# A change to a kernel

A Trainium2 kernel in raw Bass. Each change is traced through the code before it is run; then its result is given, and at the end why.

## The inputs

From the reference program:

~~~python
kernel_name = 'mk_decoder_postln_d2_seqx_r8_80f535'
~~~

The reference program's inputs, by name, type and shape:

~~~text
x: float32 [16, 256, 128]
ctx_768: float32 [16, 64, 96]
L0_attn_norm_w: float32 [128]
L0_attn_norm_b: float32 [128]
L0_attn_in_proj_w: float32 [128, 512]
L0_attn_conv_w: float32 [256, 1, 4]
L0_attn_conv_b: float32 [256]
L0_attn_x_proj_w: float32 [256, 288]
L0_attn_dt_proj_w: float32 [256, 256]
L0_attn_dt_proj_b: float32 [256]
L0_attn_A_log: float32 [256, 16]
L0_attn_D_param: float32 [256]
L0_attn_out_proj_w: float32 [256, 128]
L0_xattn_w_q: float32 [128, 1024]
L0_xattn_w_kv: float32 [96, 2048]
L0_xattn_w_out: float32 [1024, 128]
L0_xattn_b_out: float32 [128]
L0_ffn_switch_w: float32 [128, 8]
L0_ffn_switch_b: float32 [8]
L0_ffn_w1: float32 [8, 128, 512]
L0_ffn_b1: float32 [8, 512]
L0_ffn_w2: float32 [8, 512, 128]
L0_ffn_b2: float32 [8, 128]
L1_attn_WQ_w: float32 [128, 128]
L1_attn_WQ_b: float32 [128]
L1_attn_WK_w: float32 [128, 128]
L1_attn_WK_b: float32 [128]
L1_attn_WV_w: float32 [128, 128]
L1_attn_WV_b: float32 [128]
L1_attn_Wo_w: float32 [128, 128]
L1_attn_Wo_b: float32 [128]
L1_xattn_ln1_g: float32 [128]
L1_xattn_ln1_b: float32 [128]
L1_xattn_ln2_g: float32 [96]
L1_xattn_ln2_b: float32 [96]
L1_xattn_Wq: float32 [128, 128]
L1_xattn_bq: float32 [128]
L1_xattn_Wk: float32 [96, 128]
L1_xattn_bk: float32 [128]
L1_xattn_Wv: float32 [96, 128]
L1_xattn_bv: float32 [128]
L1_xattn_Wo: float32 [128, 128]
L1_xattn_bo: float32 [128]
L1_ffn_w_gate: float32 [512, 128]
L1_ffn_w_up: float32 [512, 128]
L1_ffn_w_down: float32 [128, 512]
~~~

## The kernel

This version passes the check below. Parts that the changes do not touch are left out, as marked.

~~~python
import numpy as np
import concourse.bass as bass
from concourse import mybir
from concourse.alu_op_type import AluOpType as ALU
from contextlib import ExitStack
import itertools
F32 = mybir.dt.float32
BF16 = mybir.dt.bfloat16
ACT = mybir.ActivationFunctionType
AX = mybir.AxisListType
P = 128
B, T, D = 16, 256, 128
NTILE = B * T // P
# ... lines 14 to 25 left out
    def sb(self, name, shape, dt=F32):
        return self.ctx.enter_context(self.nc.sbuf_tensor(f"{self.name}_{name}", shape, dt))
# ... lines 28 to 38 left out
    def __init__(self, stage, name, names, ahead=0):
        self.sem, self.names, self.next, self.ahead = stage.sem(name), list(names), 0, ahead
# ... lines 41 to 45 left out
    def at(self, name, u):
        return (u + self.ahead) * len(self.names) + self.names.index(name) + 1
# ... lines 48 to 85 left out
def layer_norm_stats(dve, u, src, stats, mv, own):
# ... lines 87 to 94 left out
    wait(dve, own, "aggr", u)
    dve.tensor_scalar_add(mv[:, :, 1], mv[:, :, 1], EPS).then_inc(own.sem, own.step("var"))
def layer_norm_out(dve, u, src, mv, rstd, out, own, pool_s, name, stored=None):
# ... lines 98 to 102 left out
    i.then_inc(own.sem, own.step(name))
def power_of_var(pool, u, rstd, mv, half_neg, dve_s, own):
    wait(pool, dve_s, "var", u)
    pool.tensor_tensor(rstd[:], mv[:, :, 1], half_neg[:].broadcast_to(list(rstd.shape)),
                       ALU.pow).then_inc(own.sem, own.step("rstd"))
# ... lines 108 to 111 left out
def mamba_stage(nc, x_in, x_out, w):
    DI, DS, DC = 256, 16, 4
    H = DI // P
    UB = 2
    N = UB * T
    NT = N // P
    U = B // UB
    Q = DS // 2
    SL = H * Q
    SLOTS = U * SL
# ... lines 122 to 127 left out
    with Stage(nc, "mb") as s:
# ... lines 129 to 180 left out
        B_done, dA_done, dBx_done, h_done = s.sem("B_done"), s.sem("dA_done"), s.sem("dBx_done"), s.sem("h_done")
        g_done, y_done = s.sem("g_done"), s.sem("y_done")
# ... lines 183 to 206 left out
        def ahead(eng, sem, n):
            if n > 0:
                eng.wait_ge(sem, n)
# ... lines 210 to 214 left out
        def _(sp):
# ... lines 216 to 242 left out
            sp.wait_ge(st, 16 * U)
        @block.tensor
        def _(pe):
# ... lines 246 to 261 left out
            def add_up(S):
# ... lines 263 to 268 left out
                pe.wait_ge(g_done, S + 1)
# ... lines 270 to 272 left out
            def turn(v):
# ... lines 274 to 345 left out
        def _(sc):
# ... lines 347 to 355 left out
            def decay_rates():
# ... lines 357 to 359 left out
                A(a_neg[:], a_neg[:], ACT.Copy, scale=-1.0).then_inc(w_ev, 1)
                sc.wait_ge(w_ev, H + 2)
            def decay(S):
# ... lines 363 to 366 left out
                for e in range(2):
                    a = A(dA[S % R][:, e, :, 1:], dl[j][:, :, 1:], ACT.Exp,
                          scale=a_neg[:, j, 2 * i + e:2 * i + e + 1])
                a.then_inc(dA_done, 1)
            def norm(v):
                sc.wait_ge(xnT_mm, v + 1)
                A(xnT[:, :, DC - 1:], wk[:].rearrange("p (b t) -> p b t", b=UB), ACT.Identity,
                  bias=norm_wb[:, 1:2], scale=norm_wb[:, 0:1]).then_inc(xnT_done, 1)
# ... lines 375 to 397 left out
            def log(v, j):
                n = 4 * (H * v + j)
                sc.wait_ge(soft_own, n + 1)
                A(sp_t[j][:], sp_t[j][:], ACT.Exp, scale=-1.0).then_inc(soft_own, 1)
# ... lines 402 to 447 left out
        def _(dve):
# ... lines 449 to 462 left out
            own = [0]
            def then(i):
                own[0] += 1
                i.then_inc(dve_own, 1)
                dve.wait_ge(dve_own, own[0])
# ... lines 468 to 474 left out
            def scan(S):
# ... lines 476 to 478 left out
                V.tensor_tensor_scan(h[S % R][:].rearrange("p e n -> p (e n)"),
                                     dA[S % R][:].rearrange("p e b t -> p (e b t)"),
                                     dBx[S % RP][:].rearrange("p e n -> p (e n)"), 0.0,
                                     ALU.mult, ALU.add).then_inc(h_done, 1)
            def gate(u, j):
                dve.wait_ge(y_done, u * SL + Q * (j + 1))
                ahead(dve, out_mm, u - 1)
                V.tensor_tensor(yg[u % 2][:, j, :], yps[:], xz[u % 2][:, H + j, :], ALU.mult).then_inc(gate_done, 1)
            def residual(w_):
                dve.wait_ge(out_mm, w_ + 1)
                ahead(dve, xo_done, w_)
                V.scalar_tensor_tensor(r[:].rearrange("p t d -> p (t d)"), xt[w_ % XR][:].rearrange("p t d -> p (t d)"),
                                       2.0, wk[:], ALU.mult, ALU.add).then_inc(r_done, 1)
# ... lines 492 to 523 left out
        def _(pool):
            G = nc.gpsimd
            pool.wait_ge(setup, 1)
            def inverse_std(mv, rstd, shift, own, n, done):
                G.tensor_scalar(rstd[:], mv[:, :, 1], EPS, None, ALU.add).then_inc(own, 1)
                pool.wait_ge(own, 3 * n + 1)
                G.tensor_tensor(rstd[:], rstd[:], half_neg[:].broadcast_to([P, NT]), ALU.pow).then_inc(own, 1)
                pool.wait_ge(own, 3 * n + 2)
                G.tensor_tensor(shift[:], mv[:, :, 0], rstd[:], ALU.mult).then_inc(own, 1)
                pool.wait_ge(own, 3 * n + 3)
                G.tensor_scalar(shift[:], shift[:], -1.0, None, ALU.mult).then_inc(done, 1)
            def times_c(S):
# ... lines 536 to 538 left out
                pool.wait_ge(h_done, S + 1)
                ahead(pool, y_done, S - R + 1)
                G.tensor_tensor(g[S % R][:], h[S % R][:], crep[:, 2 * i:2 * i + 2, :], ALU.mult).then_inc(g_done, 1)
# ... lines 542 to 553 left out
            def small(v, j):
# ... lines 555 to 558 left out
                G.tensor_tensor(sp_v[j][:], sp_v[j][:], sp_l[j][:], ALU.add).then_inc(sp_own, 1)
            def delta(v, j):
                pool.wait_ge(sp_own, 2 * (H * v + j) + 2)
                ahead(pool, dA_done, (v - 1) * SL + Q * (j + 1))
                G.tensor_tensor(dl[j][:].rearrange("p b t -> p (b t)"), sp_v[j][:], sp_r[j][:],
                                ALU.add).then_inc(dl_done, 1)
# ... lines 565 to 595 left out
def xattn0_stage(nc, x_in, x, w):
    NH, DH, DC, S = 16, 64, 96, 64
# ... lines 598 to 600 left out
    U, I = B, NTILE
# ... lines 602 to 605 left out
    with Stage(nc, "xa") as s:
# ... lines 607 to 619 left out
        xb = [s.sb(f"xb{k}", [P, NT, D]) for k in range(4)]
# ... lines 621 to 645 left out
        s_mm, max_done, sub_done, exp_done, sum_done = (s.sem("s_mm"), s.sem("max_done"), s.sem("sub_done"),
# ... lines 647 to 661 left out
        def _(sp):
# ... lines 663 to 675 left out
            sp.wait_ge(xo_done, U)
        @block.tensor
        def _(pe):
# ... lines 679 to 711 left out
            def scores(i):
# ... lines 713 to 715 left out
                if u >= U // 2:
                    pe.wait_ge(k1_ev, NH)
# ... lines 718 to 733 left out
            def values(n, turned):
# ... lines 735 to 776 left out
        def _(sc):
# ... lines 778 to 810 left out
            def exp(i):
                sc.wait_ge(sub_done, i + 1)
                A(e[i % ER][:], e[i % ER][:], ACT.Exp, scale=SCALE).then_inc(exp_done, 1)
            def normalise(u):
                k = u % 2
                sc.wait_ge(shift_done, u + 1)
                for t in range(NT):
                    a = A(x[:, NT * u + t, 0:D], r[k][:, t, :], ACT.Identity, bias=shift[k][:, t:t + 1],
                          scale=rstd[k][:, t:t + 1])
# ... lines 820 to 839 left out
        def _(dve):
# ... lines 841 to 853 left out
            def soften(i):
                k = i % 2
                dve.wait_ge(s_mm, i + 1)
                src = sps[k][:].rearrange("p c (h s) -> p (c h) s", s=S)
                V.tensor_reduce(mx[k][:], src, axis=AX.X, op=ALU.max).then_inc(max_done, 1)
                dve.wait_ge(max_done, i + 1)
                past(dve, pT_mm, i - ER + 1)
                V.tensor_tensor(e[i % ER][:], src, mx[k][:].unsqueeze(2).broadcast_to([P, NH, S]),
                                ALU.subtract).then_inc(sub_done, 1)
            def total(i):
                dve.wait_ge(exp_done, i + 1)
                V.tensor_reduce(sm[:], e[i % ER][:], axis=AX.X, op=ALU.add).then_inc(sum_done, 1)
# ... lines 866 to 868 left out
            def residual(u):
# ... lines 870 to 873 left out
                V.tensor_tensor(r[k][:], xb[u % 4][:], ops[:, 0:T].rearrange("p (t d) -> p t d", t=NT),
                                ALU.add).then_inc(r_done, 1)
# ... lines 876 to 891 left out
        def _(pool):
# ... lines 893 to 895 left out
            def add_bias(u):
                pool.wait_ge(x_ld[u % XR], 16 * (u // XR + 1))
                past(pool, r_done, u - 3)
                G.tensor_tensor(xb[u % 4][:], xt[u % XR][:], bias[:].unsqueeze(1).broadcast_to([P, NT, D]),
                                ALU.add).then_inc(xb_done, 1)
            def weights(i):
# ... lines 902 to 904 left out
            def inverse_std(u):
# ... lines 906 to 908 left out
                G.tensor_scalar(rstd[k][:], mv[k][:, :, 1], EPS, None, ALU.add).then_inc(std_own, 1)
# ... lines 910 to 923 left out
class Ahead:
    DC, S = 96, 64
    CT = B * S // P
    F = 512
    ROUND = 1.5 * 2.0 ** 23
    def __init__(self, nc, s):
        DC, S, CT, F = self.DC, self.S, self.CT, self.F
# ... lines 931 to 945 left out
    def scratch(self, s, w):
        DC, S, CT, F = self.DC, self.S, self.CT, self.F
# ... lines 948 to 978 left out
        S, pe_s, act_s, cT, vT = self.S, self.pe_s, self.act_s, self.cT, self.vT
# ... lines 980 to 988 left out
        for name, mat, prior in (("k", self.wk, "cT"), ("v", self.wv, "k")):
# ... lines 990 to 1000 left out
        half = [slice(0, 512), slice(512, 1024)]
# ... lines 1002 to 1014 left out
    def scalar(self, sc, banks):
        A, pe_s, act_s = self.nc.scalar.activation, self.pe_s, self.act_s
        for c in range(2):
            wait(sc, pe_s, f"cT{c}", 0)
            A(self.cT[:, 512 * c:512 * (c + 1)], banks[c][0:self.DC, :], ACT.Identity, bias=self.g2b2[:, 1:2],
              scale=self.g2b2[:, 0:1]).then_inc(act_s.sem, act_s.step(f"cT{c}"))
# ... lines 1021 to 1031 left out
        for c in range(2):
            sc.wait_ge(self.k_mm, c + 2)
            A(self.kraw[:, 512 * c:512 * (c + 1)], banks[1 - c][:], ACT.Identity,
              scale=self.g1b1[:, 0:1]).then_inc(self.k_ev, 1)
# ... lines 1036 to 1038 left out
    def vector(self, dve, banks):
        V, dve_w, wmean, wf, wtmp = self.nc.vector, self.dve_w, self.wmean, self.wf, self.wtmp
        def then(name, i):
            i.then_inc(dve_w.sem, dve_w.step(name))
            wait(dve, dve_w, name, 0)
# ... lines 1044 to 1053 left out
        for a in range(3):
            V.tensor_scalar(wtmp[:, a, :], wf[:, a, :], self.wscale[:, a:a + 1], self.ROUND, ALU.mult,
                            ALU.add).then_inc(dve_w.sem, dve_w.step(f"a{a}"))
# ... lines 1057 to 1060 left out
        wait(dve, dve_w, "b2", 0)
        for a in range(3):
            V.tensor_scalar_max(self.wt[:, a, :], wtmp[:, a, :], -1.0).then_inc(dve_w.sem, dve_w.step(f"c{a}"))
    def vector_keys(self, dve, banks):
        V = self.nc.vector
        dve.wait_ge(self.k_ev, 1)
        V.tensor_scalar(self.cvb[:], self.ones[:], self.cv[:, 0:1], None, ALU.mult).then_inc(self.k_dve, 1)
        for c in range(2):
# ... lines 1069 to 1071 left out
            V.scalar_tensor_tensor(self.kk[:, half], banks[1 - c][:], -1.0 / P, self.kraw[:, half], ALU.mult,
                                   ALU.add).then_inc(self.k_dve, 1)
    def gpsimd(self, pool, half_neg):
        power_of_var(pool, 0, self.crstd, self.cmv, half_neg, self.dve_s, self.pool_s)
def switch_stage(nc, x, x_out, w, w_ahead, ahead):
    E, F = 8, 512
    FC = F // P
    NT = 4
    U = NTILE // NT
    SLOTS = NTILE + E
# ... lines 1082 to 1088 left out
    with Stage(nc, "ff") as s:
# ... lines 1090 to 1097 left out
        index = s.sb("index", [P, SLOTS])
        ids = s.sb("ids", [P, NTILE])
        pad = s.sb("pad", [P, SLOTS])
        w1 = s.sb("w1", [P, E, F])
        w2 = s.sb("w2", [P, E, F])
        w1t = [[s.sb(f"w1t{k}{t}", [P, F]) for t in range(2)] for k in range(2)]
        b1 = s.sb("b1", [P, FC, E])
        b2 = s.sb("b2", [P, E, D])
# ... lines 1106 to 1126 left out
        expert = s.sb("expert", [P, SLOTS], mybir.dt.int32)
# ... lines 1128 to 1134 left out
        xb = [s.sb(f"xb{k}", [P, 2, D]) for k in range(2)]
# ... lines 1136 to 1148 left out
        xs_ld = [s.sem(f"xs_ld{g}") for g in range(SLOTS // GROUP)]
# ... lines 1150 to 1152 left out
        rank_mm, exp_done, own = s.sem("rank_mm"), s.sem("exp_done"), s.sem("own")
        xsT_mm, xsT_done, h_mm, hb_done, g_done = (s.sem("xsT_mm"), s.sem("xsT_done"), s.sem("h_mm"),
                                                   s.sem("hb_done"), s.sem("g_done"))
# ... lines 1156 to 1167 left out
        def at(name):
            return chain.index(name) + 1
# ... lines 1170 to 1189 left out
        def _(pe):
# ... lines 1191 to 1196 left out
            def turn(u):
# ... lines 1198 to 1208 left out
            for u in range(U + 2):
                if u < U:
                    turn(u)
                if u >= 2:
                    logits(u - 2)
            pe.wait_ge(own, at("one"))
            chosen = one[:].rearrange("p t e -> p (t e)")
# ... lines 1216 to 1226 stand in the diff
                for t in range(2):
                    m = pe.transpose(xps[u % 2][:, t * P:(t + 1) * P], xs[:, 2 * u + t, 0:D], ident[:])
                m.then_inc(xsT_mm, 1)
            def hidden(u):
                pe.wait_ge(xsT_done, u + 1)
                for t in range(2):
# ... lines 1233 to 1235 left out
                    for c in range(FC):
                        m = pe.matmul(hps[n % HR][:, c, :],
                                      w1t[u % 2][t][:, c * P:(c + 1) * P],
# ... lines 1239 to 1250 stand in the diff
                if v < SU:
                    turn_sorted(v)
                if 1 <= v <= SU:
                    hidden(v - 1)
# ... lines 1255 to 1257 left out
        def _(sc):
            A = nc.scalar.activation
            for u in range(0, U, 2):
                sc.wait_ge(xT_mm, u + 1)
# ... lines 1262 to 1276 stand in the diff
                sc.wait_ge(xsT_mm, u + 1)
                ahead_of(sc, h_mm, 2 * (u - 1))
                A(xsT[u % 2][:], xps[u % 2][:, 0:2 * P], ACT.Copy).then_inc(xsT_done, 1)
            def hidden(u):
                for t in range(2):
                    sc.wait_ge(hb_done, 2 * u + t + 1)
                    ahead_of(sc, y_mm, u - 1)
                    A(g[u % 2][t][:], hb[u % 2][t][:], ACT.Gelu_apprx_tanh).then_inc(g_done, 1)
            def normalise(u):
# ... lines 1286 to 1288 left out
                for t in range(2):
                    i = A(xo[k][:, t, :], r[k][:, t, :], ACT.Identity, bias=shift[k][:, t:t + 1],
                          scale=rstd[k][:, t:t + 1])
# ... lines 1292 to 1302 left out
        def _(dve):
# ... lines 1304 to 1315 left out
            def done(name, i):
                i.then_inc(own, 1)
                dve.wait_ge(own, at(name))
            dve.wait_ge(r_ld, 16 * len(router))
            dve.wait_ge(lg_mm, U)
# ... lines 1321 to 1344 left out
            done("before", V.tensor_tensor(upto[:], upto[:], tot[:], ALU.subtract))
# ... lines 1346 to 1348 left out
            done("own", V.tensor_tensor(place[:], place[:], one[:], ALU.mult))
            done("placef", V.tensor_reduce(placef[:], place[:], axis=AX.X, op=ALU.add))
            done("slot", V.tensor_copy(slot[:], placef[:]))
            done("ended", V.tensor_tensor(ended[:], over_tiles(ends, SLOTS),
                                          index[:].unsqueeze(2).broadcast_to([P, SLOTS, E]), ALU.is_le))
            done("expf", V.tensor_reduce(expf[:], ended[:], axis=AX.X, op=ALU.add))
            done("last", V.tensor_scalar(expf[:], expf[:], float(E - 1), None, ALU.min))
            done("expert", V.tensor_copy(expert[:], expf[:]))
            ahead.vector(dve, xps)
            dve.wait_ge(f_ld, 16 * len(experts))
            done("chosen", V.tensor_tensor(ended[:], expf[:].unsqueeze(2).broadcast_to([P, SLOTS, E]),
                                           index[:, 0:E].unsqueeze(1).broadcast_to([P, SLOTS, E]), ALU.is_equal))
# ... lines 1361 to 1367 stand in the diff
                V.tensor_copy(to[:, i * GROUP:(i + 1) * GROUP], xs[:, i * GROUP:(i + 1) * GROUP, ID]).then_inc(to_done, 1)
            def hidden(u):
                for t in range(2):
                    n = 2 * u + t
                    dve.wait_ge(h_mm, n + 1)
                    ahead_of(dve, g_done, n - 3)
# ... lines 1374 to 1382 stand in the diff
                k = u % RING
                dve.wait_ge(y_mm, u + 1)
                dve.wait_ge(xb_done, u + 1)
                ahead_of(dve, xo_done, u - RING + 1)
                for t in range(2):
                    i = V.scalar_tensor_tensor(r[k][:, t, :], yps[u % 2][:, t * D:(t + 1) * D],
                                               xs[:, 2 * u + t, PM:PM + 1], xb[u % 2][:, t, :], ALU.mult, ALU.add)
# ... lines 1390 to 1417 left out
        def _(pool):
# ... lines 1419 to 1424 left out
            pool.wait_ge(own, at("slot"))
# ... lines 1426 to 1448 left out
def joint_stage(nc, x_in, x_out, w, wl, ready):
    NH, DK, NT, U = 16, 8, T // P, B
    PAIRS, QUADS = NH // 2, NH // 4
    SL = 64
    NPR = 6 * DK
    VS = 32
    MR, XR, XBR, VR, KR = 2, 3, 6, 5, 3
    UB, F, ROUND, S = 2, ready.F, ready.ROUND, ready.S
    wt, wmean, kk, c0, vo = ready.wt, ready.wmean, ready.kk, ready.c0, ready.vo
    TT, TU, FH = UB * NT, U // UB, F // 2
# ... lines 1459 to 1462 left out
    with Stage(nc, "sa") as s:
# ... lines 1464 to 1475 left out
        xb = [s.sb(f"xb{k}", [P, NT, D]) for k in range(XBR)]
# ... lines 1477 to 1521 left out
        gu = s.sb("gu", [P, TT, 2])
        gs = s.sb("gs", [P, TT])
# ... lines 1524 to 1530 stand in the diff
        hs = s.sb("hs", [P, TT])
        hqT = s.sb("hqT", [P, TT, F], BF16)
# ... lines 1533 to 1538 left out
        mps = [s.ps(f"mps{k}", [P, 512]) for k in range(MR)]
# ... lines 1540 to 1543 left out
        tb = s.ps("tb", [P, 512])
# ... lines 1545 to 1551 left out
        M_mm, max_done, neg_own, neg_done = s.sem("M_mm"), s.sem("max_done"), s.sem("neg_own"), s.sem("neg_done")
# ... lines 1553 to 1566 left out
        gu_mm, g_done, h_done, hsc_done = s.sem("gu_mm"), s.sem("g_done"), s.sem("h_done"), s.sem("hsc_done")
# ... lines 1568 to 1571 left out
        block = s.block()
        loads = [(bo_l, wl["bo"]), (ident, w["ident"]), (wqkv, w["wqkv"]), (bqkv, w["bqkv"]), (rcos, w["rcos"]), (rsin, w["rsin"]),
                 (identb, w["identb"]), (mask_q, w["mask_q"]), (mask_k, w["mask_k"]), (woT, w["woT"]), (bo, w["bo"])]
# ... lines 1575 to 1583 stand in the diff
        def ahead(eng, sem, n):
            if n > 0:
                eng.wait_ge(sem, n)
        def on(u):
            return 0 <= u < U
# ... lines 1589 to 1592 left out
        def bank_free(pe, uses, name, u):
            at = [use[0] for use in uses].index(name)
            turns = (u - uses[at][1]) * len(uses) + at
            for t in range(turns - 1, turns - 4 * len(uses), -1):
                _, lead, emptied, per, k = uses[t % len(uses)]
                before = t // len(uses) + lead
                if on(before):
                    pe.wait_ge(emptied, per * before + k)
                    return
        def due(i, c, at):
            u, rest = divmod(PAIRS * (i + 2) + c - BASE - at, PERIOD)
# ... lines 1604 to 1614 stand in the diff
        def _(sp):
            for k in range(XR):
                sp.dma_start(xt[k][:], x_in[k]).then_inc(x_ld[k], 16)
# ... lines 1618 to 1624 stand in the diff
                    sp.wait_ge(xb_done, i + 3)
                    sp.wait_ge(xT_mm, i + 3)
                    sp.dma_start(xt[(i + 2) % XR][:], x_in[i + 2 + XR]).then_inc(x_ld[(i + 2) % XR], 16)
            sp.wait_ge(st, 16 * TU)
        @block.tensor
        def _(pe):
            pe.wait_ge(w_ld, LOADED)
            pe.wait_ge(setup, 1)
            def turn(src, half, bank, swap):
# ... lines 1634 to 1656 left out
            def scores(u, a):
# ... lines 1658 to 1670 left out
            def values(u, q):
# ... lines 1672 to 1674 left out
                pe.wait_ge(exp_done, NH * u + 4 * q + 4)
# ... lines 1676 to 1688 left out
            def turn_maxed(u, half):
                pe.wait_ge(neg_done, u + 1)
                bank_free(pe, (uses_b, uses_a)[half], f"qm{half}", u)
                turn(qs[u % 2], half, (bb, ba)[half], True).then_inc(qm_mm, 1)
# ... lines 1693 to 1697 left out
            def turn_keys(u, half):
                pe.wait_ge(ks_done, u + 1)
                bank_free(pe, (uses_a, uses_b)[half], f"kT{half}", u)
                turn(ks, half, (ba, bb)[half], True).then_inc(kT_mm, 1)
# ... lines 1702 to 1707 left out
            def turn_queries(u, half):
                pe.wait_ge(qs_done, u + 1)
                bank_free(pe, (uses_a, uses_b)[half], f"qT{half}", u)
                turn(qs[u % 2], half, (ba, bb)[half], False).then_inc(qT_mm, 1)
# ... lines 1712 to 1723 left out
            def turn_tokens(u):
                tail_bank(pe, u, "tokens", 0)
                pe.wait_ge(xo_done, UB * u + UB)
                for t in range(TT):
                    m = pe.transpose(tb[:, t * P:(t + 1) * P], x4[u % 2][:, t, :], ident[:])
                m.then_inc(yT_mm, 1)
            def context_scores(u):
                tail_bank(pe, u, "scores", 0)
                pe.wait_ge(yT_ev, u + 1)
                for t in range(TT):
                    keys = (UB * u + t // NT) * S
                    m = pe.matmul(tb[:, t * S:(t + 1) * S], yT[:, t * P:(t + 1) * P], kk[:, keys:keys + S],
                                  start=True, stop=True)
                m.then_inc(t_mm, 1)
# ... lines 1738 to 1743 left out
            def context_values(u):
                tail_bank(pe, u, "values", 0)
                pe.wait_ge(eT_ev, u + 1)
                for t in range(TT):
                    m = pe.matmul(tb[:, t * D:(t + 1) * D], eT[:, t * P:(t + 1) * P], vo[:, UB * u + t // NT, :],
                                  start=True, stop=True)
                m.then_inc(o_mm, 1)
            def turn_rounded(u):
                tail_bank(pe, u, "rounded", 0)
                pe.wait_ge(xr_done, u + 1)
                for t in range(TT):
                    m = pe.transpose(tb[:, t * P:(t + 1) * P], xr[:, t, :], ident[:])
                m.then_inc(xqT_mm, 1)
            def gate_up(u, n):
# ... lines 1758 to 1765 stand in the diff
                tail_bank(pe, u, "hidden", t)
                pe.wait_ge(hr_done, TT * u + t + 1)
                for k in range(FC):
                    m = pe.transpose(tb[:, k * P:(k + 1) * P], hh[:, t, k * P:(k + 1) * P], ident[:])
                m.then_inc(hT_mm, 1)
            def down(u):
                tail_bank(pe, u, "down", 0)
                pe.wait_ge(hT_ev, TT * u + TT)
                for t in range(TT):
                    for k in range(FC):
                        m = pe.matmul(tb[:, t * D:(t + 1) * D], hqT[:, t, k * P:(k + 1) * P],
                                      wt[:, 2, k * P:(k + 1) * P], start=(k == 0), stop=(k == FC - 1))
                m.then_inc(down_mm, 1)
            for i, c in STEPS:
                if on(i):
                    maxima(i, c)
# ... lines 1782 to 1793 stand in the diff
                        values(uv, q)
                if c == 0 and on(i + 2):
# ... lines 1796 to 1805 left out
                    turn_queries(i + 1, c - 5)
                if c == 6 and on(i - 2):
# ... lines 1808 to 1830 stand in the diff
            def weights(u, h):
                sc.wait_ge(S_mm, PAIRS * u + h // 2 + 1)
# ... lines 1833 to 1855 left out
            def normalise(u):
# ... lines 1857 to 1862 left out
                for t in range(NT):
                    a = A(x4[unit % 2][:, at + t, :], r[:, t, :], ACT.Identity, bias=shift[:, t:t + 1],
                          scale=rstd[:, t:t + 1])
                a.then_inc(xo_done, 1)
            def take_tokens(u):
                sc.wait_ge(yT_mm, u + 1)
                ahead(sc, t_mm, u)
                A(yT[:], tb[:], ACT.Copy).then_inc(yT_ev, 1)
            def soft_exp(u):
                sc.wait_ge(sub_done, u + 1)
                A(e[:], e[:], ACT.Exp, scale=SOFT).then_inc(e_done, 1)
            def take_weights(u):
                sc.wait_ge(eT_mm, u + 1)
                ahead(sc, o_mm, u)
                A(eT[:], tb[0:S, :], ACT.Copy).then_inc(eT_ev, 1)
            def norm5(u):
                sc.wait_ge(shift5_done, u + 1)
                ahead(sc, r7_done, u - 1)
                for t in range(TT):
                    a = A(x5[u % 2][:, t, :], r5[:, t, :], ACT.Identity, bias=shift5[:, t:t + 1],
                          scale=rstd5[:, t:t + 1])
                a.then_inc(x5_done, 1)
            def take_rounded(u):
                sc.wait_ge(xqT_mm, u + 1)
                ahead(sc, gu_mm, per_unit["gate"] * u)
                A(xqT[:], tb[:], ACT.Identity, bias=neg_round[:, 0:1]).then_inc(xqT_ev, 1)
            def gate(u, n):
# ... lines 1890 to 1896 stand in the diff
                  scale=hsc[:, t:t + 1]).then_inc(hr_done, 1)
            def take_hidden(u, t):
                sc.wait_ge(hT_mm, TT * u + t + 1)
                ahead(sc, down_mm, u)
                A(hqT[:, t, :], tb[:], ACT.Identity, bias=neg_round[:, 0:1]).then_inc(hT_ev, 1)
            def norm7(u):
                sc.wait_ge(shift7_done, u + 1)
                ahead(sc, st, 16 * u)
                for t in range(TT):
# ... lines 1906 to 1920 stand in the diff
                    take_hidden(u, 3)
# ... lines 1922 to 1927 stand in the diff
                    take_hidden(u, 0)
                for u in due(i, c, 24):
# ... lines 1930 to 1936 stand in the diff
                if c == 1 and on(i - 1):
                    take_maxed(i - 1, 0), take_maxed(i - 1, 1)
# ... lines 1939 to 1943 left out
                    take_values(i - 2, 1)
                if c in (5, 6) and on(i + 1):
# ... lines 1946 to 1955 stand in the diff
            V.memset(half_neg[:], -0.5)
            V.memset(neg_round[:], -ROUND)
# ... lines 1958 to 1971 left out
            def top_of(u, h):
# ... lines 1973 to 1975 left out
                V.tensor_reduce(mx[:, h, :], mps[(NH * u + h) % MR][:, 0:3 * P].rearrange("p (b k) -> p b k", k=P),
                                axis=AX.X, op=ALU.max).then_inc(max_done, 1)
            def negate(u):
                n = 5 * u
                dve.wait_ge(max_done, NH * (u + 1))
# ... lines 1981 to 1988 left out
                V.tensor_tensor(top, top, into(0), ALU.add).then_inc(neg_own, 1)
# ... lines 1990 to 1992 left out
                V.tensor_tensor(top, top, into(1), ALU.add).then_inc(neg_own, 1)
                dve.wait_ge(neg_own, n + 5)
                V.tensor_scalar(into(2), top, -1.0, None, ALU.mult).then_inc(neg_done, 1)
            def bias(u, t):
# ... lines 1997 to 1999 left out
                V.tensor_tensor(qkv[:, t, :], (bb, ba)[t][:, 0:3 * D], bqkv[:], ALU.add).then_inc(qkv_ev, 1)
# ... lines 2001 to 2012 left out
            def residual(u):
# ... lines 2014 to 2016 left out
                V.tensor_tensor(r[:], xb[u % XBR][:], bb[:, 0:T].rearrange("p (t d) -> p t d", t=NT),
                                ALU.add).then_inc(r_done, 1)
# ... lines 2019 to 2029 left out
            def then(i):
                i.then_inc(tail_own, 1)
                dve.wait_ge(tail_own, next(count))
# ... lines 2033 to 2042 left out
            def soften(u):
                dve.wait_ge(t_mm, u + 1)
                dve.wait_ge(irstd_done, u + 1)
                ahead(dve, eT_mm, u)
                for t in range(TT):
                    keys = (UB * u + t // NT) * S
                    i = V.scalar_tensor_tensor(e[:, t, :], tb[:, t * S:(t + 1) * S], irstd[:, t:t + 1],
                                               c0[:, keys:keys + S], ALU.mult, ALU.add)
                i.then_inc(scaled, 1)
                dve.wait_ge(scaled, u + 1)
                then(V.tensor_reduce(emx[:], e[:], axis=AX.X, op=ALU.max))
                V.tensor_tensor(e[:], e[:], emx[:].unsqueeze(2).broadcast_to([P, TT, S]),
                                ALU.subtract).then_inc(sub_done, 1)
# ... lines 2056 to 2060 left out
            def residual5(u):
# ... lines 2062 to 2064 left out
                V.tensor_tensor(r5[:], yb[:], tb[:].rearrange("p (t d) -> p t d", t=TT), ALU.add).then_inc(r5_done, 1)
# ... lines 2066 to 2077 left out
            def scale_x(u):
                dve.wait_ge(x5_done, u + 1)
                then(V.tensor_reduce(am[:], x5[u % 2][:], axis=AX.X, op=ALU.max, apply_absolute_value=True))
                then(V.tensor_scalar(am[:], am[:], 1e-5, 1.0 / 127.0, ALU.max, ALU.mult))
                ahead(dve, xr_done, u)
                V.reciprocal(scx[:], am[:]).then_inc(scx_done, 1)
                ahead(dve, g_done, per_unit["gate"] * u)
                then(V.tensor_tensor(gu[:], am[:].unsqueeze(2).broadcast_to([P, TT, 2]),
                                     hw[:].unsqueeze(1).broadcast_to([P, TT, 2]), ALU.mult))
                then(V.tensor_tensor(gs[:], gu[:, :, 0], gu[:, :, 1], ALU.mult))
            def gated(u, n):
# ... lines 2089 to 2098 stand in the diff
                dve.wait_ge(h_done, m + 1)
                i = V.tensor_reduce(ham[:, t:t + 1], hh[:, t, :], axis=AX.X, op=ALU.max, apply_absolute_value=True)
                if t < TT - 1:
                    return
                then(i)
                then(V.tensor_scalar(ham[:], ham[:], 1e-5, 1.0 / 127.0, ALU.max, ALU.mult))
                V.reciprocal(hsc[:], ham[:]).then_inc(hsc_done, 1)
                then(V.tensor_scalar(hs[:], ham[:], wmean[:, 2:3], None, ALU.mult))
            def residual7(u):
                dve.wait_ge(down_mm, u + 1)
                ahead(dve, out_done, u)
                for t in range(TT):
                    i = V.scalar_tensor_tensor(r7[:, t, :], tb[:, t * D:(t + 1) * D], hs[:, t:t + 1], x5[u % 2][:, t, :],
                                               ALU.mult, ALU.add)
                i.then_inc(r7_done, 1)
                dve.wait_ge(r7_done, u + 1)
                for t in range(TT):
                    i = V.bn_stats(stats7[:, t, :], r7[:, t, :])
                then(i)
                for t in range(TT):
                    i = V.bn_aggr(mv7[:, t, :], stats7[:, t, :])
                then(i)
                V.tensor_scalar_add(mv7[:, :, 1], mv7[:, :, 1], EPS).then_inc(var7, 1)
# ... lines 2122 to 2125 left out
            for i, c in STEPS:
# ... lines 2127 to 2137 left out
                    take_keys(i + 1, c - 3)
                if c in (4, 5) and on(i - 2):
# ... lines 2140 to 2148 stand in the diff
                for u in due(i, c, 7):
                    shifted5(u)
# ... lines 2151 to 2161 stand in the diff
            G = nc.gpsimd
            pool.wait_ge(setup, 1)
# ... lines 2164 to 2168 left out
            def part(a, qk, count=1):
                a = a[:, qk].rearrange("p t h d -> p (t h) d").unsqueeze(2)
                return a if count == 1 else a.broadcast_to([P, NT * NH, count, DK])
# ... lines 2172 to 2199 left out
            def rope(u):
# ... lines 2201 to 2218 left out
                G.tensor_tensor(ra[:], ra[:], rb[:], ALU.add).then_inc(rope_done, 1)
            def add_bias(u):
                pool.wait_ge(x_ld[u % XR], 16 * (u // XR + 1))
                ahead(pool, r_done, u - XBR + 1)
                G.tensor_tensor(xb[u % XBR][:], xt[u % XR][:], bo[:].unsqueeze(1).broadcast_to([P, NT, D]),
                                ALU.add).then_inc(xb_done, 1)
            def inverse_std(u):
# ... lines 2226 to 2228 left out
                G.tensor_scalar(rstd[:], mv[:, :, 1], EPS, None, ALU.add).then_inc(std_own, 1)
# ... lines 2230 to 2247 left out
            def bias_tokens(u):
                pool.wait_ge(xo_done, UB * u + UB)
                ahead(pool, r5_done, u)
                G.tensor_tensor(yb[:], x4[u % 2][:], bo_l[:].unsqueeze(1).broadcast_to([P, TT, D]),
                                ALU.add).then_inc(yb_done, 1)
# ... lines 2253 to 2255 left out
            def grow_x(u):
                pool.wait_ge(scx_done, u + 1)
                ahead(pool, xqT_mm, u)
                for t in range(TT):
                    i = G.tensor_scalar(xr[:, t, :], x5[u % 2][:, t, :], scx[:, t:t + 1], ROUND, ALU.mult, ALU.add)
                i.then_inc(xr_done, 1)
# ... lines 2262 to 2274 stand in the diff
                if c == 1 and on(i + 1):
                    parts_q(i + 1)
# ... lines 2277 to 2323 left out
def switch_layout(i):
# ... lines 2325 to 2327 left out
    return {
# ... lines 2329 to 2339 left out
        "b2": np.tile(p["b2"], (P, 1, 1)),
    }
def attn_layout(i):
    p = {k[8:]: v for k, v in i.items() if k.startswith("L1_attn_")}
    dk, half = 8, 4
# ... lines 2345 to 2347 left out
    scale = np.float32(1.0 / np.sqrt(np.float32(dk)))
# ... lines 2349 to 2368 left out
def quant_layout(i):
    down = i["L1_ffn_w_down"].T.reshape(4, P, D).transpose(1, 0, 2).reshape(P, 512)
# ... lines 2371 to 2378 left out
def decoder(nc, x, weights, out):
# ... lines 2380 to 2383 left out
    with Stage(nc, "ah") as s:
        tokens = s.sb("tokens", [P, NTILE, 132])
        xattn0_stage(nc, first, tokens, weights["xa"])
        ahead = Ahead(nc, s)
        switch_stage(nc, tokens, routed, weights["ff"], weights["tl"], ahead)
        joint_stage(nc, rows, out, weights["sa"], weights["tl"], ahead)
def kernel(**inputs):
# ... lines 2391 to 2401 left out
    weights = {name: {**shared, **{k: dram(f"{name}_w_{k}", a) for k, a in layout(inputs).items()}}
# ... lines 2403 to 2407 left out
~~~

## The check

Each version is built for the chip and then run in the instruction-level simulator with its race detector on. The run must end, and the outputs must be finite and agree with the reference within bounds. A version can fail by a data race, a semaphore race, a deadlock, NaN or inf, wrong values, a read of memory that it has not written, or a refusal by the build. The simulator fills memory that was never written with NaN and refuses most reads of bytes that still belong to an earlier tile.

## Change 1, to the kernel above

~~~diff
--- before.py
+++ after.py
@@ -1216,11 +1216,9 @@
             for n in range(2):
                 m = pe.matmul(lps[:, n * NTILE * E:(n + 1) * NTILE * E], earlier[:, n, :], chosen, start=True, stop=True)
             m.then_inc(rank_mm, 1)
-            pe.wait_ge(own, at("expert"))
-            expert_of = [pe.value_load(expert[0:1, n:n + 1], min_val=0, max_val=E - 1) for n in range(SLOTS // 2)]
             ahead.tensor(pe, ident, xps)
             pe.wait_ge(f_ld, 16 * len(experts))
-            expert_of += [pe.value_load(expert[0:1, n:n + 1], min_val=0, max_val=E - 1) for n in range(SLOTS // 2, SLOTS)]
+            pe.wait_ge(own, at("expert"))
             def turn_sorted(u):
                 pe.wait_ge(xs_ld[2 * u // GROUP], 16)
                 ahead_of(pe, xsT_done, u - 1)
@@ -1239,12 +1237,13 @@
                                       xsT[u % 2][:, t * P:(t + 1) * P], start=True, stop=True)
                     m.then_inc(h_mm, 1)
             def outward(u):
+                ex = [pe.value_load(expert[0:1, 2 * u + t:2 * u + t + 1], min_val=0, max_val=E - 1) for t in range(2)]
                 ahead_of(pe, r_done, u - 1)
                 for t in range(2):
                     pe.wait_ge(g_done, 2 * u + t + 1)
                     for c in range(FC):
                         m = pe.matmul(yps[u % 2][:, t * D:(t + 1) * D], g[u % 2][t][:, c, :],
-                                      w2[:, bass.ds(expert_of[2 * u + t], 1), c * D:(c + 1) * D].rearrange("p a d -> p (a d)"),
+                                      w2[:, bass.ds(ex[t], 1), c * D:(c + 1) * D].rearrange("p a d -> p (a d)"),
                                       start=(c == 0), stop=(c == FC - 1))
                 m.then_inc(y_mm, 1)
             for v in range(SU + 2):
@@ -1262,15 +1261,14 @@
                 A(xT[u][:], turned[u % XB], ACT.Copy).then_inc(xT_act, 1)
             sc.wait_ge(own, at("sub"))
             A(df[:], df[:], ACT.Exp).then_inc(exp_done, 1)
-            sc.wait_ge(own, at("expert"))
-            expert_of = [sc.value_load(expert[0:1, n:n + 1], min_val=0, max_val=E - 1) for n in range(SLOTS // 2)]
             ahead.scalar(sc, xps)
             sc.wait_ge(f_ld, 16 * len(experts))
-            expert_of += [sc.value_load(expert[0:1, n:n + 1], min_val=0, max_val=E - 1) for n in range(SLOTS // 2, SLOTS)]
+            sc.wait_ge(own, at("expert"))
             def first_weights(u):
+                ex = [sc.value_load(expert[0:1, 2 * u + t:2 * u + t + 1], min_val=0, max_val=E - 1) for t in range(2)]
                 for t in range(2):
                     ahead_of(sc, h_mm, 2 * u + t - 3)
-                    A(w1t[u % 2][t][:], w1[:, bass.ds(expert_of[2 * u + t], 1), :].rearrange("p a f -> p (a f)"),
+                    A(w1t[u % 2][t][:], w1[:, bass.ds(ex[t], 1), :].rearrange("p a f -> p (a f)"),
                       ACT.Copy).then_inc(w1t_done, 1)
             first_weights(0)
             def turn_sorted(u):
@@ -1361,7 +1359,6 @@
             done("b1p", V.tensor_tensor(b1p[:], ended[:].unsqueeze(2).broadcast_to([P, SLOTS, FC, E]),
                                         b1[:].unsqueeze(1).broadcast_to([P, SLOTS, FC, E]), ALU.mult))
             done("b1s", V.tensor_reduce(b1s[:], b1p[:], axis=AX.X, op=ALU.add))
-            expert_of = [dve.value_load(expert[0:1, n:n + 1], min_val=0, max_val=E - 1) for n in range(SLOTS)]
             ahead.vector_keys(dve, xps)
             def targets(i):
                 dve.wait_ge(xs_ld[i], 16)
@@ -1374,9 +1371,10 @@
                     V.tensor_tensor(hb[u % 2][t][:], hps[n % HR][:], b1s[:, n, :].unsqueeze(2).broadcast_to([P, FC, P]),
                                     ALU.add).then_inc(hb_done, 1)
             def residual(u):
+                ex = [dve.value_load(expert[0:1, 2 * u + t:2 * u + t + 1], min_val=0, max_val=E - 1) for t in range(2)]
                 for t in range(2):
                     n = 2 * u + t
-                    i = V.scalar_tensor_tensor(xb[u % 2][:, t, :], b2[:, bass.ds(expert_of[2 * u + t], 1), :].rearrange("p a d -> p (a d)"),
+                    i = V.scalar_tensor_tensor(xb[u % 2][:, t, :], b2[:, bass.ds(ex[t], 1), :].rearrange("p a d -> p (a d)"),
                                                xs[:, n, PM:PM + 1], xs[:, n, 0:D], ALU.mult, ALU.add)
                 i.then_inc(xb_done, 1)
             def outward(u):
@@ -1524,7 +1522,7 @@
         xr = s.sb("xr", [P, TT, D])
         xqT = s.sb("xqT", [P, N], BF16)
         gt = [s.sb(f"gt{k}", [P, FH]) for k in range(2)]
-        gg = s.sb("gg", [P, FH])
+        gg = [s.sb(f"gg{k}", [P, FH]) for k in range(2)]
         hh = s.sb("hh", [P, TT, F])
         ham = s.sb("ham", [P, TT])
         hsc = s.sb("hsc", [P, TT])
@@ -1575,9 +1573,9 @@
         LOADED = 16 * len(loads)
         STEPS = [(i, c) for i in range(-2, U + 8) for c in range(PAIRS)]
         GATES = (11, 12, 13, 14, 15, 18, 19, 20)
-        MID = {5: ("weights", 0), 23: ("hidden", 0), 24: ("hidden", 2)}
-        END = {0: ("tokens", 0), 1: ("scores", 0), 5: ("values", 0), 10: ("rounded", 0), 23: ("hidden", 1),
-               24: ("hidden", 3), 25: ("down", 0), **{at: ("gate", n) for n, at in enumerate(GATES)}}
+        MID = {0: ("tokens", 0), 1: ("scores", 0), 5: ("weights", 0), 23: ("hidden", 0), 24: ("hidden", 2),
+               25: ("down", 0), **{at: ("gate", n) for n, at in enumerate(GATES)}}
+        END = {5: ("values", 0), 10: ("rounded", 0), 23: ("hidden", 1), 24: ("hidden", 3)}
         per_unit = {"gate": len(GATES), "hidden": TT}
         emptied_by = {"tokens": yT_ev, "scores": scaled, "weights": eT_ev, "values": r5_done, "rounded": xqT_ev,
                       "gate": h_done, "hidden": hT_ev, "down": r7_done}
@@ -1604,11 +1602,17 @@
             return [u] if rest == 0 and 0 <= u < TU else []
         turns = [(u, name, n) for i, c in STEPS for where in (MID, END) for at, (name, n) in where.items()
                  for u in due(i, c, at)]
+        last_banks = [tb] + mps
+        def bank_at(u, name, n):
+            return n % len(last_banks) if u == TU - 1 and name == "gate" else 0
         def tail_bank(pe, u, name, n):
-            at = turns.index((u, name, n))
-            if at > 0:
-                v, last, k = turns[at - 1]
-                pe.wait_ge(emptied_by[last], v * per_unit.get(last, 1) + k + 1)
+            k = bank_at(u, name, n)
+            before = [turn for turn in turns[:turns.index((u, name, n))] if bank_at(*turn) == k]
+            if before:
+                v, last, m = before[-1]
+                pe.wait_ge(emptied_by[last], v * per_unit.get(last, 1) + m + 1)
+            elif k > 0:
+                pe.wait_ge(max_done, NH * U)
         def scored(i, c):
             return (i - 1, c - 2) if c >= 2 else (i - 2, c + 6)
         @block.sync
@@ -1618,7 +1622,7 @@
             for dst, src in loads:
                 sp.dma_start(dst[:], src).then_inc(w_ld, 16)
             for i, c in STEPS:
-                for u in due(i, c, 28):
+                for u in due(i, c, 27):
                     sp.wait_ge(out_done, u + 1)
                     sp.dma_start(x_out[u], xo[:]).then_inc(st, 16)
                 if c == 7 and on(i + 2 + XR) and on(i + 2):
@@ -1758,8 +1762,9 @@
                 tail_bank(pe, u, "gate", n)
                 t, half = divmod(n, 2)
                 pe.wait_ge(xqT_ev, u + 1)
+                bank = last_banks[bank_at(u, "gate", n)]
                 for k in range(2):
-                    m = pe.matmul(tb[:, k * FH:(k + 1) * FH], xqT[:, t * P:(t + 1) * P],
+                    m = pe.matmul(bank[:, k * FH:(k + 1) * FH], xqT[:, t * P:(t + 1) * P],
                                   wt[:, k, half * FH:(half + 1) * FH], start=True, stop=True)
                 m.then_inc(gu_mm, 1)
             def turn_hidden(u, t):
@@ -1782,12 +1787,21 @@
                 us, a = scored(i, c)
                 if on(us):
                     scores(us, a)
+                for u in due(i, c, 0):
+                    turn_tokens(u)
+                for u in due(i, c, 1):
+                    context_scores(u)
                 for u in due(i, c, 5):
                     turn_weights(u)
                 for u in due(i, c, 23):
                     turn_hidden(u, 0)
                 for u in due(i, c, 24):
                     turn_hidden(u, 2)
+                for u in due(i, c, 25):
+                    down(u)
+                for n, at in enumerate(GATES):
+                    for u in due(i, c, at):
+                        gate_up(u, n)
                 if c % 2 == 0:
                     uv, q = (i - 1, c // 2 - 2) if c >= 4 else (i - 2, c // 2 + 2)
                     if on(uv):
@@ -1808,23 +1822,14 @@
                     turn_attn(i - 2)
                 if c == 7 and on(i - 2):
                     project_out(i - 2)
-                for u in due(i, c, 0):
-                    turn_tokens(u)
-                for u in due(i, c, 1):
-                    context_scores(u)
                 for u in due(i, c, 5):
                     context_values(u)
                 for u in due(i, c, 10):
                     turn_rounded(u)
-                for n, at in enumerate(GATES):
-                    for u in due(i, c, at):
-                        gate_up(u, n)
                 for u in due(i, c, 23):
                     turn_hidden(u, 1)
                 for u in due(i, c, 24):
                     turn_hidden(u, 3)
-                for u in due(i, c, 25):
-                    down(u)
         @block.scalar
         def _(sc):
             A = nc.scalar.activation
@@ -1890,7 +1895,7 @@
                 m = u * per_unit["gate"] + n
                 sc.wait_ge(gu_mm, m + 1)
                 ahead(sc, h_done, m - 1)
-                A(gt[m % 2][:], tb[:, 0:FH], ACT.Tanh, scale=gu[:, n // 2, 0:1]).then_inc(g_done, 1)
+                A(gt[m % 2][:], last_banks[bank_at(u, "gate", n)][:, 0:FH], ACT.Tanh, scale=gu[:, n // 2, 0:1]).then_inc(g_done, 1)
             def grow(u, t):
                 sc.wait_ge(hsc_done, u + 1)
                 A(hh[:, t, :], hh[:, t, :], ACT.Identity, bias=rounder[:, 0:1],
@@ -1906,15 +1911,10 @@
                     a = A(xo[:, t, :], r7[:, t, :], ACT.Identity, bias=shift7[:, t:t + 1], scale=rstd7[:, t:t + 1])
                 a.then_inc(out_done, 1)
             for i, c in STEPS:
-                for u in due(i, c, 1):
-                    take_tokens(u)
-                for u in due(i, c, 3):
+                for u in due(i, c, 2):
                     soft_exp(u)
                 for u in due(i, c, 11):
                     take_rounded(u)
-                for n, at in enumerate(GATES):
-                    for u in due(i, c, at + 1):
-                        gate(u, n)
                 for u in due(i, c, 24):
                     take_hidden(u, 1)
                 for u in due(i, c, 25):
@@ -1922,6 +1922,11 @@
                 us, a = scored(i, c)
                 if on(us):
                     weights(us, 2 * a), weights(us, 2 * a + 1)
+                for n, at in enumerate(GATES):
+                    for u in due(i, c, at):
+                        gate(u, n)
+                for u in due(i, c, 0):
+                    take_tokens(u)
                 for u in due(i, c, 5):
                     take_weights(u)
                 for u in due(i, c, 23):
@@ -1930,7 +1935,11 @@
                     take_hidden(u, 2)
                 for u in due(i, c, 8):
                     norm5(u)
-                for u in due(i, c, 28):
+                for u in due(i, c, 21):
+                    grow(u, 0), grow(u, 1)
+                for u in due(i, c, 22):
+                    grow(u, 2), grow(u, 3)
+                for u in due(i, c, 27):
                     norm7(u)
                 if c == 0 and on(i + 2):
                     take_x(i + 2)
@@ -1946,10 +1955,6 @@
                     take_queries(i + 1, c - 5)
                 if c == 6 and on(i - 2):
                     take_attn(i - 2)
-                for u in due(i, c, 22):
-                    grow(u, 0), grow(u, 1)
-                for u in due(i, c, 23):
-                    grow(u, 2), grow(u, 3)
         @block.vector
         def _(dve):
             V = nc.vector
@@ -2089,10 +2094,12 @@
                 t, half = divmod(n, 2)
                 m = u * per_unit["gate"] + n
                 dve.wait_ge(g_done, m + 1)
-                then(V.scalar_tensor_tensor(gg[:], gt[m % 2][:], 1.0, tb[:, 0:FH], ALU.add, ALU.mult))
+                ahead(dve, h_done, m - 1)
+                bank = last_banks[bank_at(u, "gate", n)]
+                then(V.scalar_tensor_tensor(gg[m % 2][:], gt[m % 2][:], 1.0, bank[:, 0:FH], ALU.add, ALU.mult))
                 if half == 0:
                     ahead(dve, hT_mm, TT * (u - 1) + t + 1)
-                V.scalar_tensor_tensor(hh[:, t, half * FH:(half + 1) * FH], tb[:, FH:F], gs[:, t:t + 1], gg[:], ALU.mult,
+                V.scalar_tensor_tensor(hh[:, t, half * FH:(half + 1) * FH], bank[:, FH:F], gs[:, t:t + 1], gg[m % 2][:], ALU.mult,
                                        ALU.mult).then_inc(h_done, 1)
                 if half == 0:
                     return
@@ -2140,9 +2147,9 @@
                     divide(i - 2, c - 4)
                 for u in due(i, c, 0):
                     of_tokens(u)
+                for u in due(i, c, 1):
+                    soften(u)
                 for u in due(i, c, 2):
-                    soften(u)
-                for u in due(i, c, 3):
                     total(u)
                 for u in due(i, c, 6):
                     residual5(u)
@@ -2151,11 +2158,11 @@
                 for u in due(i, c, 8):
                     scale_x(u)
                 for n, at in enumerate(GATES):
-                    for u in due(i, c, at + 1):
+                    for u in due(i, c, at):
                         gated(u, n)
+                for u in due(i, c, 25):
+                    residual7(u)
                 for u in due(i, c, 26):
-                    residual7(u)
-                for u in due(i, c, 27):
                     shifted7(u)
         @block.gpsimd
         def _(pool):
@@ -2262,13 +2269,13 @@
             for i, c in STEPS:
                 for u in due(i, c, 1):
                     power_in(u)
-                for u in due(i, c, 4):
+                for u in due(i, c, 3):
                     weigh(u)
                 for u in due(i, c, 7):
                     power5(u)
                 for u in due(i, c, 9):
                     grow_x(u)
-                for u in due(i, c, 27):
+                for u in due(i, c, 26):
                     power7(u)
                 if c == 0 and on(i + 1):
                     parts_k(i + 1)
~~~

### Trace

1. The diff, in order.
 - Switch stage, PE, ACT and DVE: the up-front `value_load`s of `expert` go. Each is replaced by two loads inside `outward`, `first_weights` and `residual`. `wait_ge(own, at("expert"))` moves behind `ahead.tensor` and `ahead.scalar`.
 - Joint stage: `gg` becomes two buffers.
 - `MID`/`END` are redistributed: tokens, scores, down and all gates go to MID.
 - `bank_at` and `last_banks` put the last unit's gates on `tb`, `mps[0]`, `mps[1]`; `tail_bank` follows them.
 - Store step goes from 28 to 27. PE order follows MID/END.
 - ACT: gate from at+1 to at, take_tokens 1→0, soft_exp 3→2, grow 22/23→21/22, norm7 28→27.
 - DVE: soften 2→1, total 3→2, gated to at, residual7 26→25, shifted7 27→26.
 - Pool: weigh 4→3, power7 27→26.

2. Does each engine still see `expert` before loading it? PE and ACT wait `own >= at("expert")` before any call of `outward` or `first_weights`. On DVE, `done("expert", ...)` waits for its own increment, and `residual` comes later. `own` rises only through `done` on DVE. SLOTS = 32+8 = 40 and each pair u loads columns 2u and 2u+1; u=0 gives 0,1 and u=19 gives 38,39, inside the tensor. Matmul and activation operands use `bass.ds(ex[t], 1)` as before. `f_ld` is still waited before `w1` and `w2`. The total stays 40 loads per engine, so register demand does not grow by count.

3. The removed early wait also held back `ahead.tensor`. Could it now overwrite an `xps` bank that an earlier reader still needs? PE still passes `pe.wait_ge(own, at("one"))`, and DVE reaches that only after `dve.wait_ge(lg_mm, U)`, so all the logits, which consume the turned tokens, have completed. The rank matmul writes `lps`, a separate name. `ahead.vector` runs after "expert" in DVE order, and nothing before "expert" on DVE is printed as waiting on `ahead.tensor`. The later wait therefore adds no cycle.

4. Turn order. The printed factors suggest two attention units of 8 steps per tail unit; PERIOD itself is left out. With 16, the residues are: tokens 0, scores 1, gates 5–7 of u-1 at 2–4, weights and values 5, hidden 7 and 8, down 9, rounded 10, gates 0–4 at 11–15. No two tail units share a step. Inside a step PE emits 0, 1, 5, 23, 24, 25, GATES, which is the dict order of `MID`, then 5, 10, 23, 24, the order of `END`. `turns.index` therefore matches the real issue order.

5. Gate chain, first unit. Rounded is in END at 10. Gate 0 is in MID at 11 and waits `xqT_ev`, which ACT makes at the start of step 11, before `weights`. ACT `gate` at 11 comes after `weights(us, ...)`, whose scores PE issues before MID. DVE `gated` ends step 11. Gate 1 at PE step 12 waits `h_done >= 1`. PE step s depends on DVE step s-1 for this chain, so no cycle appears.

6. `gg[m % 2]`: for m=2, `ahead(dve, h_done, 1)` means gated 0 has finished reading slot 0. For m=63, `h_done >= 62` covers m=61. The read in the second instruction follows `then`, which waits `tail_own`. `gt[m % 2]` has the matching ACT wait `ahead(sc, h_done, m - 1)`. The extra buffer costs 256·4 = 1024 bytes per partition.

7. The last unit, u=7: `last_banks` has 1+MR = 3 entries.
 - Gates 0..7 use banks 0,1,2,0,1,2,0,1. Gate 0 follows rounded(7) in `tb`.
 - Gates 1 and 2 have no predecessor in `mps` and wait `max_done >= 16·16 = 256`, the count of all `top_of` reductions. `top_of` shows one increment per head, so 256 is reachable and means every printed reader of `mps` has finished. If another lead-in used `mps`, the lines are not printed.
 - Gate 3 waits `h_done >= 57`, after gate 0; gate 4 waits 58, after gate 1; gate 7 waits 61.
 - Hidden 0 in `tb` finds gate 6 as its predecessor and waits 63; its `hr_done` wait implies gate 7 too.
 
 ACT reads `bank[:, 0:FH]` and only then raises `g_done`; DVE reads the same bank after that. PE rewrites it only after `h_done`. Two engines never hold one of these banks at once, which is the PSUM page's rule in the Trainium skill. FH = 256, so two halves fill one 512-column bank exactly.

8. Are PE, ACT and DVE using the same bank? All three call `bank_at(u, "gate", n)`; for u<7 it returns 0, that is `tb`. The closure names are set before any block runs. `k` is local in `tail_bank`; `gate_up` fetches `bank` before its own `k` loop.

9. Softmax part. Scores in MID at 1 wait `yT_ev`, made by ACT at 0. `soften` at 1 waits `t_mm` from the same step's MID and `irstd_done` from Pool's first item at step 1, fed by `of_tokens` at DVE step 0. `soft_exp` at 2 waits `sub_done` from DVE step 1; `total` at 2 waits ACT's early item of step 2; `weigh` is at 3; weights are at PE 5. Gate 5 of u-1 at residue 2 waits `scaled` from DVE step 1. All waits point backwards or to an earlier item of the step.

10. Tokens: PE now waits `xo_done >= 2u+2` in MID of step 0, and ACT waits `yT_mm` in the same step before its later items. Could the `normalise` that makes that count stand behind `take_tokens` in the same ACT step? BASE and the `normalise` call are left out, so this stays open. A printed clue on one side: `of_tokens` keeps its step 0.

11. Tail end. Grow 0,1 at ACT 21 wait `hsc_done` from DVE 20; grow 2,3 at 22. Hidden 0 is PE 23 MID, hidden 1 END; take_hidden(1) opens ACT 24; hidden 2 follows in MID; take_hidden(3) opens ACT 25; `down` in MID at 25 waits `hT_ev >= 4u+4`. DVE `residual7` at 25 waits `down_mm`; rounded(u+1), one residue later, waits `r7_done`. power7 and shifted7 at 26 follow `var7` from 25; norm7 and the store at 27. `ahead(dve, out_done, u)` guards r7 and `ahead(sc, st, 16 * u)` guards `xo`; neither changed.

12. Weighing. No printed line leaves an access unordered, and the arithmetic is unaltered. The riskiest new access is PE's gate 1 of the last unit into `mps[0]`, closed by `pe.wait_ge(max_done, NH * U)`. The remaining doubt is step 10's unseen `normalise` placement, a possible deadlock. The forecast is a pass.

Verdict before the run: it passes the check (chance of passing: 79 in 100).

### Result

The version passed the check. It also gave the right result on a Trainium2 chip.

## Why change 1 passed

A near version failed with a data race:

~~~text
RaceCondition: Single-core race (core 0)
WRITE(sa_gg) without proper synchronization with prior op READ(sa_gg) which is DVE instruction #2087, but this WRITE is only synchronized with DVE instructions through #2086.
[cut]
~~~

From that version to this one:

~~~diff
--- before.py
+++ after.py
@@ -1523,5 +1523,5 @@
         xqT = s.sb("xqT", [P, N], BF16)
         gt = [s.sb(f"gt{k}", [P, FH]) for k in range(2)]
-        gg = s.sb("gg", [P, FH])
+        gg = [s.sb(f"gg{k}", [P, FH]) for k in range(2)]
         hh = s.sb("hh", [P, TT, F])
         ham = s.sb("ham", [P, TT])
@@ -2095,9 +2095,10 @@
                 m = u * per_unit["gate"] + n
                 dve.wait_ge(g_done, m + 1)
+                ahead(dve, h_done, m - 1)
                 bank = last_banks[bank_at(u, "gate", n)]
-                then(V.scalar_tensor_tensor(gg[:], gt[m % 2][:], 1.0, bank[:, 0:FH], ALU.add, ALU.mult))
+                then(V.scalar_tensor_tensor(gg[m % 2][:], gt[m % 2][:], 1.0, bank[:, 0:FH], ALU.add, ALU.mult))
                 if half == 0:
                     ahead(dve, hT_mm, TT * (u - 1) + t + 1)
-                V.scalar_tensor_tensor(hh[:, t, half * FH:(half + 1) * FH], bank[:, FH:F], gs[:, t:t + 1], gg[:], ALU.mult,
+                V.scalar_tensor_tensor(hh[:, t, half * FH:(half + 1) * FH], bank[:, FH:F], gs[:, t:t + 1], gg[m % 2][:], ALU.mult,
                                        ALU.mult).then_inc(h_done, 1)
                 if half == 0:
~~~

It could most easily have broken in `gated`, on `gg`. While every gate used `tb`, `tail_bank` made gate m wait, directly or through the turns between, for gate m-1's `h_done`, so `g_done` at m+1 implied that gate m-1's read of `gg` had ended. In the last unit three banks rotate, so from its gate 1 on the bank predecessor is gate m-3 or, for gates 1 and 2, only `max_done`. The ACT wait `ahead(sc, h_done, m - 1)` reaches gate m-2 only.

An odd gate ends with `dve.wait_ge(h_done, m + 1)`; an even one returns at `if half == 0:` without it. With one `gg`, the next odd gate's write then follows an unwaited read. The message fits: READ(sa_gg) is DVE #2087, the write is synchronized through #2086. Likely #2086 is gate 0's `gg` write, closed by `then`, and #2087 its `hh` instruction; the message does not name the gates.

Here `gg[m % 2]` moves the conflict back to gate m-2, and `ahead(dve, h_done, m - 1)` waits for exactly that read: gate 57 waits 56, gate 63 waits 62.

The deciding rule is the message's: DVE issue order alone does not order a write behind an earlier read. The VectorE page of the Trainium skill states a semaphore need for read-after-write. The near version on a chip: not run.

The trace in hindsight. Step 6 decided it: h_done at m-1 covers gate m-2, and m=63 waits 62, covering m=61; both recount correctly. It did not ask what a single `gg` would do once the banks rotate, and step 12 named `mps[0]` the riskiest access instead. Step 7's waits 57, 58, 61 and 63 and the 256 recount correctly with U=16, TU=8.

Step 2's "`own` rises only through `done` on DVE" rests partly on left-out lines, as do step 4's period of 16 and step 7's `mps` readers. Step 10 stayed open on BASE and the `normalise` call; the pass settles that no deadlock follows in this run.

To carry over. When a change spreads a chain over more PSUM banks, recheck each single SBUF scratch buffer that the old one-bank wait ordered indirectly, and count which earlier use the remaining semaphore wait actually covers.
